# Mamba-style mixer, layer norm, grouped top-4 expert routing, shared expert

A Trainium2 kernel in raw Bass, and a series of changes to it. Each change is traced through the code, then its result is given.

The kernel first runs NT tiles of 512 tokens through a gated convolution mixer, a layer norm, a routing gate and a shared expert, with PE, ACT, DVE and Pool each running a `tile` function that overlaps tile t with routing work of tile t - 1. Pool scatters each routed row into `x_buf`, grouped by expert, and DVE builds tables that name the expert and the rows of each 128-row tile. A second loop takes these tiles four at a time (a quad), computes the expert products from high and low float32r parts, and scatters the results to `y_buf`. The four results of each token are then read into `y_in`, paired, summed with the token's row of `res` and normalised. Engines are ordered only by named semaphores with explicit counts; PSUM banks are shared by column ranges, bank 3 holding gate logits, ranks, totals and the first table.

## The inputs

The reference program's inputs, by name, type and shape:

~~~text
L0_attn_x: float32 [2, 2048, 256]
L0_attn_W_in: float32 [1024, 256]
L0_attn_conv_w: float32 [512, 1, 4]
L0_attn_conv_b: float32 [512]
L0_attn_W_x: float32 [160, 512]
L0_attn_W_dt: float32 [512, 32]
L0_attn_b_dt: float32 [512]
L0_attn_W_out: float32 [256, 512]
L0_ffn_gate_w: float32 [16, 256]
L0_ffn_gate_bias: float32 [16]
L0_ffn_Wg: float32 [16, 128, 256]
L0_ffn_Wu: float32 [16, 128, 256]
L0_ffn_Wd: float32 [16, 256, 128]
L0_ffn_Ws_g: float32 [256, 256]
L0_ffn_Ws_u: float32 [256, 256]
L0_ffn_Ws_d: float32 [256, 256]
~~~

## The kernel

This version passes the check below. Parts that the changes do not touch are left out, as marked.

~~~python
import concourse.bass as bass
from concourse import mybir
from contextlib import ExitStack
P = 128
F32 = mybir.dt.float32
F32R = mybir.dt.float32r
BF16 = mybir.dt.bfloat16
I32 = mybir.dt.int32
ALU = mybir.AluOpType
ACT = mybir.ActivationFunctionType
AX_X = mybir.AxisListType.X
EPS = 1e-5
SCALE = 2.5
TOP = 4
GROUPS_KEPT = 2
LOWEST = 3e38
RSQRT_MAGIC = float(0x5F3759DF)
NEWTON = 3
EXP_MAX = 2.0 ** 60
def mamba_moe(nc, x_tok, x_T, w_in_T, conv_w, conv_b, w_x_T, w_dt_T, b_dt, w_out_T,
              gate_w_T, gate_bias, wg_T, wu_T, wd_T, ws_g_T, ws_u_T, ws_d_T, out, seq_len):
    N, D = x_tok.shape
    DI = w_in_T.shape[1] // 2
    R = w_dt_T.shape[0]
    TAPS = conv_w.shape[2]
    E, _, I = wg_T.shape
    SH = ws_d_T.shape[0]
    T = 512
    NT = N // T
    SUB = T // P
    KD, KI, KS = D // P, DI // P, SH // P
    NG = 4
    EG = E // NG
    ROW = D + 2 * E
    HALVES = 2
    HT = NT // HALVES
    CAP = N // HALVES + P
    IDLE = E * CAP
    HALF = IDLE + P
    RING = 4
    HTILES = -(-(N // HALVES * TOP // P + E) // (SUB * RING)) * SUB * RING
    NTILES = HALVES * HTILES
    HALO = TAPS - 1
    x_buf = nc.dram_tensor("x_buf", (HALVES * HALF, ROW), F32).ap()
    y_buf = nc.dram_tensor("y_buf", (TOP * N, D), F32).ap()
    with ExitStack() as ctx:
        def sb(name, shape, dt=F32, scope=ctx):
            return scope.enter_context(nc.sbuf_tensor(name, shape, dt))
        def sem(name):
            return ctx.enter_context(nc.semaphore(name))
        psum = ctx.enter_context(nc.psum_tensor("psum", [P, 8, T], F32))
# ... lines 52 to 68 left out
        NORMED = N // HALVES // P
# ... lines 70 to 150 left out
        names = """w_in_in w_x_in w_dt_in w_out_in gate_in w_sgu_in w_sd_in consts_in
            win_h win_l wdt_h wdt_l gw_h gw_l wsgu_h wsgu_l
            ones_ready keep_one keep_ready pre_zero id_zero id_ready tri_one tri_ready before_one before_ready const_ready
            xT_in xtok_in x_hi_done x_lo_done s1_mm s1_evac halo_done conv_step tap_done conv_step_pool xc_done m_done
            wx_mm dt_hi dt_lo wdt_mm exp_done exp_clamped ln_done sp_done y_done
            wout_mm ln_in bn bn_mv norm_step x1_done x1_twice xt_mm x1T_h x1T_l
            gate_mm gate_sum gate_exp route_step sel_done rank_mm routed row_x sent
            sgu_mm ssilu h_done sd_mm res_done
            raw_in table_step table_mm table_done pad_at_done pad_ready pads_out ew_hi ew_lo ew_lo_pool
            tile_in0 tile_in1 tile_in2 tile_in3 t_mm t_h t_l gu_mm g_silu e_mul at_mm a_h a_l y_mm
            y_evac y_id_done y_sent0_0 y_sent0_1 y_sent1_0 y_sent1_1
            y_in0 y_in1 y_in2 y_in3 y_in4 y_in5 y_in6 y_in7 y_paired
            y_used0 y_used1 y_used2 y_used3 y_used4 y_used5 y_used6 y_used7 y_paired_dve y_summed
            o_bn o_agg o_norm o_ready o_done stored""".split()
        s = {n: sem(n) for n in names}
        def at_least_alone(eng, name, n):
            if isinstance(n, int):
                return at_least(eng, name, n)
            n = eng.to_reg(n)
            eng.wait_ge(s["ones_ready"], 1)
            eng.wait_ge(s[name], n)
        def at_least(eng, name, n):
            if isinstance(n, int) and n <= 0:
                return
            eng.wait_ge(s[name], n)
        TABLE_STEPS = 16
        def table_bank(h, i):
            at = (3 * SUB + 1) * E + i * HTILES
            return psum[0:1, (3, 5)[h], at:at + HTILES]
        NORM_STEPS = 4 + 3 * NEWTON
        NQ = NTILES // SUB
        def quad(j, u):
            return RING * j + u, u % RING, j + u // RING, u % 2
        def table_values(eng, table, q, most):
            return nc.values_load_multi_w_load_instructions(
                table[0:1, bass.ds(SUB * q, SUB)], engines=(eng.engine,), min_val=0, max_val=most,
                skip_runtime_bounds_check_because="the table is clamped to these bounds")[1]
        def quads_left(j):
            return RING if isinstance(j, int) and j == NB - 1 else 2 * RING
        def is_first(j, u):
            return isinstance(j, int) and j == 0 and u == 0
        HQ, HB = HTILES // SUB, HTILES // SUB // RING
        NB = HALVES * HB
        HG = HT
        assert HB > HG
        def half_of(j, u):
            return ((j if isinstance(j, int) else j.min_val) * RING + u) // HQ
        def group_of(j):
            return j - (NB - HG)
        def each_quad(eng, iteration):
# ... lines 201 to 210 left out
            body(NB - 1)
        def sums_beside(j):
            return (j if isinstance(j, int) else j.min_val) >= NB - HG
        LAG = 2
# ... lines 215 to 231 left out
        def slots_of(g):
            n = g - HG
            return [((i + SUB) if n % 2 == 0 else i, n // 2 + 1 if n % 2 == 0 else HG + n // 2 + 1) for i in range(SUB)]
        def sum_of(g, i):
            return psum[:, 2 * (g - HG) + i // 2, (i % 2) * D:(i % 2 + 1) * D]
        PART = E // 4
        gu_parts = [slice(i * PART, (i + 1) * PART) for i in range(4)]
        d_parts = [slice(0, E // 2), slice(E // 2, E)]
        GU_POOL = 4
        CONV_DVE = KI // 2
        STEPS_DVE, STEPS_POOL = HALO * CONV_DVE, HALO * (KI - CONV_DVE)
        tap_out = [sg[:, 0, :], sg[:, 1, :], sh[:, 0, :], sh[:, 1, :], zs[:, 2, :], zs[:, 3, :]]
        assert len(tap_out) == STEPS_POOL
        def tap_added(eng, t, n):
            if isinstance(t, int) and not 0 < t < NT:
                return
            at_least(eng, "conv_step_pool", STEPS_POOL * t + n)
# ... lines 249 to 251 left out
        def _(sp_):
# ... lines 253 to 295 left out
            EQ = E // SUB
# ... lines 297 to 338 left out
        def _(pool):
# ... lines 340 to 362 left out
            def conv(t):
                for n in range(STEPS_POOL):
                    c = CONV_DVE + n // HALO
                    at_least(pool, "tap_done", STEPS_POOL * (t - 1) + n + 1)
                    if n % HALO:
                        tap_added(pool, t, n)
                    nc.gpsimd.tensor_tensor(xc[:, c, :], xc[:, c, :], tap_out[n], ALU.add) \
                             .then_inc(s["conv_step_pool"], 1)
            def gate_product(t):
                for c in range(KI):
                    at_least(pool, "xc_done", KI * t + c + 1)
                    at_least(pool, "s1_evac", 2 * KI * t + KI + c + 1)
                    if c == 0:
                        at_least(pool, "wout_mm", 2 * t)
                    nc.gpsimd.tensor_tensor(m[:, c, :], xc[:, c, :], zs[:, c, :], ALU.mult).then_inc(s["m_done"], 1)
            def x_low(t):
                at_least(pool, "x_hi_done", t + 1)
                at_least(pool, "s1_mm", 2 * KI * t)
                nc.gpsimd.tensor_tensor(x_lo[:, :, :], xT[:, :, :], x_hi[:, :, :].bitcast(F32), ALU.subtract) \
                         .then_inc(s["x_lo_done"], 1)
# ... lines 383 to 385 left out
                for b in range(SUB):
                    for k in range(TOP):
                        nc.gpsimd.indirect_dma_start(
                            out=x_buf, out_offset=bass.IndirectOffsetOnAxis(ap=row_id[:, b, k:k + 1], axis=0),
                            in_=row[:, b, :], in_offset=None).then_inc(s["sent"], 16)
            x_low(0)
            gate_product(0)
            x_low(1)
            def tile(t, first=False, more=True):
                conv(t + 1)
                gate_product(t + 1)
                if more:
                    x_low(t + 2)
                if not first:
                    send(t - 1)
            tile(0, first=True)
            with pool.Fori(1, NT - 2) as t:
                tile(t)
            tile(NT - 2, more=False)
            for i in range(GU_POOL):
                r = gu_parts[i]
                if i >= len(gu_parts) // 2:
                    at_least(pool, "wout_mm", 2 * NT)
                at_least(pool, "ew_hi", i + 1)
                nc.gpsimd.tensor_tensor(ew_gu_lo[:, r, :, :], raw_gu[:, r, :, :], ew_gu_hi[:, r, :, :].bitcast(F32),
                                        ALU.subtract).then_inc(s["ew_lo_pool"], 1)
            send(NT - 2)
            send(NT - 1, row_end, row_id_end)
            def pair(g, i, u, n):
                at_least(pool, f"y_in{u}", 16 * n)
                nc.gpsimd.tensor_tensor(y_in[u][:, 0:2, :], y_in[u][:, 0:2, :], y_in[u][:, 2:4, :], ALU.add) \
                         .then_inc(s["y_paired"], 1)
            def send_results(j, u):
                q, slot, turn, par = quad(j, u)
                if sums_beside(j) and not (isinstance(j, int) and (group_of(j), u) in blocks_behind):
                    pair(group_of(j), u, u, group_of(j) + 1)
                at_least_alone(pool, "y_evac", q + 1)
                at_least_alone(pool, "y_id_done", SUB * (q + 1))
                for i in range(SUB):
                    nc.gpsimd.indirect_dma_start(
                        out=y_buf, out_offset=bass.IndirectOffsetOnAxis(ap=y_id[slot][:, i:i + 1], axis=0),
# ... lines 427 to 437 left out
        def _(pe):
            def in_proj(t, chunks):
                for j in chunks:
                    if j == 0:
                        at_least(pe, "x_hi_done", t + 1)
                        at_least(pe, "x_lo_done", t + 1)
                    at_least(pe, "s1_evac", 2 * KI * t + j - 1)
                    for k in range(KD):
                        mm = split_mm(pe, psum[:, j % 2, :], win_hi[:, k, j * P:(j + 1) * P],
                                      win_lo[:, k, j * P:(j + 1) * P], x_hi[:, k, :], x_lo[:, k, :],
                                      k == 0, k == KD - 1)
                    mm.then_inc(s["s1_mm"], 1)
# ... lines 450 to 455 left out
            def dt_out(t, chunks):
                at_least(pe, "dt_lo", t + 1)
                at_least(pe, "x1T_h", t)
                at_least(pe, "x1T_l", t)
                for c in chunks:
                    if c >= 2:
                        at_least(pe, "sp_done", KI * t + c - 1)
                    pe.matmul(psum[:, 4 + c % 2, :], wdt_hi[:, c * P:(c + 1) * P], dt[:, :], start=True, stop=False)
                    pe.matmul(psum[:, 4 + c % 2, :], wdt_lo[:, c * P:(c + 1) * P], dt[0:R, :],
                              start=False, stop=True).then_inc(s["wdt_mm"], 1)
# ... lines 466 to 473 left out
            def transposes(t):
                for b in range(SUB):
                    at_least(pe, "x1_done", SUB * t + b + 1)
                    for k in range(KD):
                        mm = pe.transpose(psum[:, 4 + k, b * P:(b + 1) * P], x1[:, b, k * P:(k + 1) * P], ident[:, :])
                mm.then_inc(s["xt_mm"], 1)
            def gate(t):
                at_least(pe, "x1T_h", t + 1)
                at_least(pe, "x1T_l", t + 1)
                at_least(pe, "gate_sum", t)
                for b in range(SUB):
                    r = slice(b * P, (b + 1) * P)
                    for k in range(KD):
                        o = psum[:, 3, b * 2 * E:(b + 1) * 2 * E]
                        pe.matmul(o, x1T_hi[:, k, r], gw_split[:, k, :], start=k == 0, stop=False)
                        mm = pe.matmul(o, x1T_lo[:, k, r], gw_split[:, k, :], start=False, stop=k == KD - 1)
                mm.then_inc(s["gate_mm"], 1)
            def shared_up(t, i):
                at_least(pe, "res_done", 2 * t)
                at_least(pe, "h_done", KS * t + i)
                for j in range(2):
                    c = slice(j * SH + i * P, j * SH + (i + 1) * P)
                    for k in range(KD):
                        mm = split_mm(pe, psum[:, 6 + j, :], wsgu_hi[:, k, c], wsgu_lo[:, k, c],
                                      x1T_hi[:, k, :], x1T_lo[:, k, :], k == 0, k == KD - 1)
                mm.then_inc(s["sgu_mm"], 1)
            def ranks(t):
                at_least(pe, "sel_done", t + 1)
                at_least(pe, "routed", t)
                for b in range(SUB):
                    o = psum[:, 3, (2 * SUB + b) * E:(2 * SUB + b + 1) * E]
                    pe.matmul(o, tri[:, :], sel16[:, b, :], start=True, stop=b == 0)
                    for q in range(b):
                        pe.matmul(o, ones[:, :], sel16[:, q, :], start=False, stop=q == b - 1)
                for b in range(SUB):
                    mm = pe.matmul(psum[:, 3, 3 * SUB * E:(3 * SUB + 1) * E], ones[:, :], sel16[:, b, :],
                                   start=b == 0, stop=b == SUB - 1)
                mm.then_inc(s["rank_mm"], 1)
            def shared_down(t):
                at_least(pe, "h_done", KS * (t + 1))
                for b in range(SUB):
                    o = psum[:, 6 + b // 2, (b % 2) * D:(b % 2 + 1) * D]
                    for c in range(KS):
                        mm = pe.matmul(o, sh[:, c, b * P:(b + 1) * P], wsd[:, c, :], start=c == 0, stop=c == KS - 1)
                    if b % 2:
                        mm.then_inc(s["sd_mm"], 1)
            def table_mm(h):
                at_least(pe, "table_step", TABLE_STEPS * (h + 1))
                for i, v in enumerate((tile_ef, tile_row)):
                    mm = pe.matmul(table_bank(h, i), v[:, :], ident[:, 0:HTILES], start=True, stop=True)
                mm.then_inc(s["table_mm"], 1)
            def tile(t, first=False, last=False):
                dt_out(t, range(0, 2))
                if not last:
                    in_proj(t + 1, range(0, KI))
                dt_out(t, range(2, KI))
                if not first:
                    shared_up(t - 1, 0)
                if not last:
                    in_proj(t + 1, range(KI, KI + 2))
                out_proj(t)
                if not last:
                    in_proj(t + 1, range(KI + 2, 2 * KI))
                if not first:
                    shared_up(t - 1, 1)
                if last:
                    table_mm(0)
                if not first and not last:
                    ranks(t - 1)
                if not last:
                    dt_in(t + 1)
                transposes(t)
                if last:
                    ranks(t - 1)
                if not first:
                    shared_down(t - 1)
                gate(t)
# ... lines 551 to 576 left out
            def turn_x(j, u):
                q, slot, turn, par = quad(j, u)
                at_least(pe, f"tile_in{slot}", 16 * SUB * (turn + 1))
                for k in range(KD):
                    at_least(pe, "t_l", KD * (q - 1) + k + 1)
                    for i in range(SUB):
                        mm = pe.transpose(psum[:, 2 + k, i * P:(i + 1) * P],
                                          tiles_in[:, slot, i, k * P:(k + 1) * P], ident[:, :])
                    mm.then_inc(s["t_mm"], 1)
            def gate_up(j, u, experts):
                q, slot, turn, par = quad(j, u)
                at_least(pe, "t_l", KD * (q + 1))
                at_least(pe, "e_mul", SUB * q)
                for i, e in enumerate(experts):
                    o = psum[:, i // 2, (i % 2) * 2 * I:(i % 2 + 1) * 2 * I]
                    r = slice(i * P, (i + 1) * P)
                    for k in range(KD):
# ... lines 594 to 596 left out
                        mm = pe.matmul(o, t_lo[par][:, k, r], w_hi, start=False, stop=k == KD - 1)
                mm.then_inc(s["gu_mm"], 1)
            def turn_act(j, u):
                q, slot, turn, par = quad(j, u)
                at_least(pe, "e_mul", SUB * (q + 1))
                at_least(pe, "a_l", q)
                for i in range(SUB):
                    mm = pe.transpose(psum[:, 4, i * P:(i + 1) * P], e_act[:, i, :], ident[:, :])
                mm.then_inc(s["at_mm"], 1)
            def down(j, u, experts):
                q, slot, turn, par = quad(j, u)
                if isinstance(q, int):
                    at_least(pe, "ew_lo", len(gu_parts) - GU_POOL + len(d_parts))
                    at_least(pe, "res_done", 2 * NT)
                at_least(pe, "a_l", q + 1)
                at_least(pe, "y_evac", q)
                for i, e in enumerate(experts):
                    o = psum[:, 6 + i // 2, (i % 2) * D:(i % 2 + 1) * D]
                    r = slice(i * P, (i + 1) * P)
# ... lines 616 to 618 left out
                    mm = pe.matmul(o, a_lo[:, r], w_hi, start=False, stop=True)
                mm.then_inc(s["y_mm"], 1)
            def iteration(j, u):
                q, left = RING * j + u, quads_left(j)
# ... lines 623 to 634 left out
                    if u == RING - 1:
                        at_least(pe, "table_done", 4)
            at_least(pe, "table_done", 2)
            at_least(pe, "routed", NT)
            turn_x(0, 0)
            turn_x(0, 1)
            at_least(pe, "ew_lo", len(gu_parts) - GU_POOL)
            at_least(pe, "ew_lo_pool", GU_POOL)
            gate_up(0, 0, tile_experts(0))
            shared_down(NT - 1)
            each_quad(pe, iteration)
            down(NB - 1, RING - 1, tile_experts(NQ - 1))
            at_least(pe, "y_evac", NQ)
            for g in range(HG, HALVES * HG):
                for i, (u, n) in enumerate(slots_of(g)):
                    at_least(pe, "y_paired", SUB * g + i + 1 - len(blocks_behind))
                    terms = (res[:, SUB * g + i, :], y_in[u][:, 0, :], y_in[u][:, 1, :])
                    for k, v in enumerate(terms):
                        mm = pe.matmul(sum_of(g, i), ident[:, :], v, start=k == 0, stop=k == len(terms) - 1)
                    mm.then_inc(s[f"y_used{u}"], 1)
        @block.scalar
        def _(act):
            A = nc.scalar.activation
            def split_x(t):
                at_least(act, "xT_in", 16 * (t + 1))
                at_least(act, "s1_mm", 2 * KI * t)
                A(x_hi[:, :, :], xT[:, :, :], ACT.Copy).then_inc(s["x_hi_done"], 1)
            def conv_in(t, chunks):
                for c in chunks:
# ... lines 664 to 668 left out
                    A(xc[:, c, :], psum[:, c % 2, :], ACT.Identity, bias=cbias[:, c:c + 1],
                      scale=taps[:, c, HALO:HALO + 1]).then_inc(s["s1_evac"], 1)
            def taps_out(t, steps):
                for n in steps:
# ... lines 673 to 676 left out
                    at_least(act, "sd_mm", 2 * (t - 2))
                    A(tap_out[n], xs[:, c, k:k + T], ACT.Copy, scale=taps[:, c, k:k + 1]).then_inc(s["tap_done"], 1)
            def silu_z(t, chunks):
                for c in chunks:
# ... lines 681 to 692 left out
            def dt_high(t):
                at_least(act, "wx_mm", t + 1)
                at_least(act, "wdt_mm", KI * t)
                A(dt[:, :], psum[0:2 * R, 2, :], ACT.Copy).then_inc(s["dt_hi"], 1)
            def exps(t, chunks):
                for c in chunks:
                    at_least(act, "wdt_mm", KI * t + c + 1)
                    at_least(act, "y_done", KI * t)
                    A(sp[:, c, :], psum[:, 4 + c % 2, :], ACT.Exp, bias=dtbias[:, c:c + 1]).then_inc(s["exp_done"], 1)
            def logs(t, chunks):
                for c in chunks:
                    at_least(act, "exp_clamped", KI * t + c + 1)
                    A(sp[:, c, :], sp[:, c, :], ACT.Ln, bias=1.0).then_inc(s["ln_done"], 1)
            def x1T_high(t):
                at_least(act, "xt_mm", t + 1)
                at_least(act, "sgu_mm", KS * t)
                A(x1T_hi[:, :, :], psum[:, 4:4 + KD, :], ACT.Copy).then_inc(s["x1T_h"], 1)
            def gate_exp(t):
                at_least(act, "gate_sum", t + 1)
                A(score[:, :, :], score[:, :, :], ACT.Exp, scale=-1.0).then_inc(s["gate_exp"], 1)
            def shared_silu(t, i):
                at_least(act, "sgu_mm", KS * t + i + 1)
                tap_added(act, t + 2, i + 1)
                A(sg[:, i, :], psum[:, 6, :], ACT.Silu).then_inc(s["ssilu"], 1)
            def copy_row(t, row=row):
                at_least(act, "x1_done", SUB * (t + 1))
                if row is not row_end:
                    at_least(act, "sent", 16 * SUB * TOP * t)
                A(row[:, :, 0:D], x1[:, :, :], ACT.Copy).then_inc(s["row_x"], 1)
                A(res[:, bass.ds(t * SUB, SUB), :], x1[:, :, :], ACT.Copy, scale=2.0).then_inc(s["x1_twice"], 1)
            def weights_high(i):
                at_least(act, "raw_in", 16 * 3 * E)
                at_least(act, "s1_mm", 2 * KI * NT)
                at_least(act, "m_done", KI * NT)
                at_least(act, "wx_mm", NT)
                A(ew_gu_hi[:, gu_parts[i], :, :], raw_gu[:, gu_parts[i], :, :], ACT.Copy).then_inc(s["ew_hi"], 1)
            def tile(t, first=False, last=False, more=True):
                exps(t, range(0, 2))
                if not last:
                    conv_in(t + 1, range(0, 1))
                logs(t, range(0, 2))
                if not last:
                    conv_in(t + 1, range(1, KI))
                exps(t, range(2, KI))
                if not last:
                    taps_out(t + 1, range(0, 1))
                logs(t, range(2, KI))
                if not last:
                    taps_out(t + 1, range(1, STEPS_POOL))
                if last:
                    weights_high(0)
                if not first:
                    shared_silu(t - 1, 0)
                if last:
                    weights_high(1)
                if not last:
                    silu_z(t + 1, range(0, 2))
                if not first:
                    copy_row(t - 1)
                if last:
                    weights_high(2)
                if not last:
                    silu_xc(t + 1)
                    silu_z(t + 1, range(2, KI))
                if not first:
                    shared_silu(t - 1, 1)
                if last:
                    weights_high(3)
                if more:
                    split_x(t + 2)
                if not last:
                    dt_high(t + 1)
                nc.scalar.preload_act_table_set("natural_log_exp_and_others")
                x1T_high(t)
                if last:
                    copy_row(t, row_end)
                gate_exp(t)
            act.wait_ge(s["w_in_in"], 16)
            A(win_hi[:, :, :], win_f, ACT.Copy).then_inc(s["win_h"], 1)
            split_x(0)
            act.wait_ge(s["consts_in"], 64)
            conv_in(0, range(KI))
            silu_z(0, range(KI))
            silu_xc(0)
            act.wait_ge(s["w_dt_in"], 32)
            A(wdt_hi[:, :], wdt_f, ACT.Copy).then_inc(s["wdt_h"], 1)
            dt_high(0)
            act.wait_ge(s["gate_in"], 16)
            A(gw_hi, gw[:, :, :], ACT.Copy).then_inc(s["gw_h"], 1)
            act.wait_ge(s["w_sgu_in"], 32)
            A(wsgu_hi[:, :, :], wsgu_f, ACT.Copy).then_inc(s["wsgu_h"], 1)
            act.wait_ge(s["win_l"], 1)
            act.wait_ge(s["wdt_l"], 1)
            act.wait_ge(s["wsgu_l"], 1)
            split_x(1)
            nc.scalar.preload_act_table_set("natural_log_exp_and_others")
            tile(0, first=True)
            tile(1)
            with act.Fori(2, NT - 2) as t:
                tile(t)
            tile(NT - 2, more=False)
# ... lines 794 to 798 left out
            for r in d_parts:
                A(ew_d_hi[:, r, :], raw_d[:, r, :], ACT.Copy).then_inc(s["ew_hi"], 1)
            def x_high(j, u, k):
                q, slot, turn, par = quad(j, u)
                at_least(act, "t_mm", KD * q + k + 1)
                at_least(act, "gu_mm", q - 1)
                A(t_hi[par][:, k, :], psum[:, 2 + k, :], ACT.Copy).then_inc(s["t_h"], 1)
            def gate_silu(j, u):
                q, slot, turn, par = quad(j, u)
# ... lines 808 to 811 left out
            def act_high(j, u):
                q, slot, turn, par = quad(j, u)
                at_least(act, "at_mm", q + 1)
                at_least(act, "y_mm", q)
                A(a_hi[:, :], psum[:, 4, :], ACT.Copy).then_inc(s["a_h"], 1)
            def result(j, u):
                q, slot, turn, par = quad(j, u)
# ... lines 819 to 822 left out
            def out_norm(k):
                first, n = norm_blocks(k)
                at_least(act, "o_ready", k + 1)
                for b in range(first, first + n):
                    g, i = b // SUB, b % SUB
                    A(res[:, b, :], sum_of(g, i) if g >= HG else res[:, b, :], ACT.Identity,
                      bias=o_shift[k % 2][:, b - first:b - first + 1],
                      scale=o_rstd[k % 2][:, b - first:b - first + 1]).then_inc(s["o_done"], 1)
                    if i == SUB - 1:
                        at_least(act, "o_done", b + 1)
# ... lines 833 to 836 left out
                if u + 2 < quads_left(j):
                    for k in range(KD):
                        x_high(j, u + 2, k)
                if not is_first(j, u):
                    result(j, u - 1)
                act_high(j, u)
            at_least(act, "ew_lo", len(gu_parts) - GU_POOL)
            at_least(act, "ew_lo_pool", GU_POOL)
            for u in range(2):
                for k in range(KD):
                    x_high(0, u, k)
            each_quad(act, iteration)
            result(NB - 1, RING - 1)
            for k in range(1 + HG):
                out_norm(k)
        @block.vector
        def _(dve):
            V = nc.vector
            def f32(ap):
                return ap.bitcast(F32)
# ... lines 857 to 871 left out
            def halo(t):
                at_least(dve, "conv_step", STEPS_DVE * t)
                at_least(dve, "conv_step_pool", STEPS_POOL * t)
                at_least(dve, "s1_evac", 2 * KI * (t - 1) + KI)
                V.tensor_scalar(xs[:, :, 0:HALO], xs[:, :, T:T + HALO], keep[:, bass.ds(t, 1)], None, ALU.mult) \
                 .then_inc(s["halo_done"], 1)
            def conv(t, chunks):
                for c in chunks:
                    for k in range(HALO):
                        n = STEPS_DVE * t + HALO * c + k
                        if k == 0:
                            at_least(dve, "s1_evac", 2 * KI * t + c + 1)
                            at_least(dve, "halo_done", t + 1)
                        elif c < CONV_DVE:
                            at_least(dve, "conv_step", n)
                        else:
                            at_least(dve, "conv_step_pool", n - STEPS_DVE)
                        V.scalar_tensor_tensor(xc[:, c, :], xs[:, c, k:k + T], taps[:, c, k:k + 1], xc[:, c, :],
                                               ALU.mult, ALU.add).then_inc(s["conv_step"] if c < CONV_DVE else s["conv_step_pool"], 1)
# ... lines 891 to 894 left out
            def clamp(t, chunks):
                for c in chunks:
                    at_least(dve, "exp_done", KI * t + c + 1)
                    V.tensor_scalar(sp[:, c, :], sp[:, c, :], EXP_MAX, None, ALU.min).then_inc(s["exp_clamped"], 1)
            def softplus(t, chunks):
                for c in chunks:
                    at_least(dve, "ln_done", KI * t + c + 1)
                    V.scalar_tensor_tensor(sp[:, c, :], psum[:, 4 + c % 2, :], dtbias[:, c:c + 1], sp[:, c, :],
                                           ALU.add, ALU.max).then_inc(s["sp_done"], 1)
                for c in chunks:
                    at_least(dve, "sp_done", KI * t + c + 1)
                    at_least(dve, "m_done", KI * t + c + 1)
                    V.tensor_tensor(m[:, c, :], m[:, c, :], sp[:, c, :], ALU.mult).then_inc(s["y_done"], 1)
            def layer_norm(t):
# ... lines 909 to 927 left out
                for b in range(SUB):
                    V.tensor_scalar(x1[:, b, :], x1[:, b, :], mv[:, b, 0:1], rstd[:, b:b + 1],
                                    ALU.subtract, ALU.mult).then_inc(s["x1_done"], 1)
            def x1T_low(t):
                at_least(dve, "x1T_h", t + 1)
                V.tensor_tensor(x1T_lo[:, :, :], psum[:, 4:4 + KD, :], f32(x1T_hi[:, :, :]), ALU.subtract) \
                 .then_inc(s["x1T_l"], 1)
            def shared_act(t, i):
                at_least(dve, "ssilu", KS * t + i + 1)
                tap_added(dve, t + 2, KS + i + 1)
                at_least(dve, "sd_mm", 2 * t)
                V.tensor_tensor(sh[:, i, :], sg[:, i, :], psum[:, 7, :], ALU.mult).then_inc(s["h_done"], 1)
# ... lines 940 to 947 left out
            STEPS = 45
            def step(ins, t, wait=True, alone=False):
                done[0] += 1
                ins.then_inc(s["route_step"], 1)
                if wait:
                    (at_least_alone if alone else at_least)(dve, "route_step", STEPS * t + done[0])
            def flat(ap):
                return ap.rearrange("p b e -> p (b e)")
            def route(t):
                done[0] = 0
                dve.wait_ge(s["gate_mm"], t + 1)
                V.tensor_reduce(score[:, :, :], psum[:, 3, 0:2 * SUB * E].rearrange("p (b i e) -> p b e i", i=2, e=E),
                                axis=AX_X, op=ALU.add).then_inc(s["gate_sum"], 1)
                dve.wait_ge(s["gate_exp"], t + 1)
                step(V.tensor_scalar(flat(sfc[:, :, :]), flat(score[:, :, :]), 1.0, None, ALU.add), t)
                step(V.reciprocal(flat(score[:, :, :]), flat(sfc[:, :, :])), t)
                step(V.tensor_tensor(sfc[:, :, :], score[:, :, :],
                                     gbias[:, :].unsqueeze(1).to_broadcast([P, SUB, E]), ALU.add), t)
                grp = flat(sfc[:, :, :]).rearrange("p (g j k) -> p g j k", j=2, k=2)
                mx, mn = (v[:, :, :, :].rearrange("p b g k -> p (b g) k") for v in (pmx, pmn))
                step(V.tensor_tensor(mx, grp[:, :, 0, :], grp[:, :, 1, :], ALU.max), t, False)
                step(V.tensor_tensor(mn, grp[:, :, 0, :], grp[:, :, 1, :], ALU.min), t)
                step(V.tensor_tensor(g1[:, :], mx[:, :, 0], mx[:, :, 1], ALU.max), t, False)
                step(V.tensor_tensor(g2[:, :], mx[:, :, 0], mx[:, :, 1], ALU.min), t, False)
                step(V.tensor_tensor(g3[:, :], mn[:, :, 0], mn[:, :, 1], ALU.max), t)
                step(V.tensor_tensor(g2[:, :], g2[:, :], g3[:, :], ALU.max), t)
                step(V.tensor_tensor(gsc[:, :], g1[:, :], g2[:, :], ALU.add), t)
            def pick(t):
                gs = gsc[:, :].rearrange("p (b g) -> p b g", g=NG)
                one, other = (gs.unsqueeze(a).to_broadcast([P, SUB, NG, NG]) for a in (3, 2))
                ca, cb = (v[:, :, :, :] for v in (cmp_a, cmp_b))
                step(V.tensor_tensor(ca, other, one, ALU.is_gt), t, False)
                step(V.tensor_tensor(cb, other, one, ALU.is_equal), t)
                step(V.tensor_tensor(cb, cb, before[:, :, :].unsqueeze(1).to_broadcast([P, SUB, NG, NG]), ALU.mult), t)
                step(V.tensor_tensor(ca, ca, cb, ALU.add), t)
                step(V.tensor_reduce(g1[:, :], ca.rearrange("p b g k -> p (b g) k"), axis=AX_X, op=ALU.add), t)
                step(V.tensor_scalar(gkeep[:, :], g1[:, :], float(GROUPS_KEPT), None, ALU.is_lt), t)
                step(V.tensor_scalar(gpen[:, :], gkeep[:, :], 1.0, LOWEST, ALU.subtract, ALU.mult), t, False)
                pk = picked[:, :, :].rearrange("p b (g j) -> p (b g) j", j=EG)
                sf = sfc[:, :, :].rearrange("p b (g j) -> p (b g) j", j=EG)
                step(V.tensor_tensor(pk, sf, gkeep[:, :].unsqueeze(2).to_broadcast([P, SUB * NG, EG]), ALU.mult), t)
                step(V.tensor_tensor(pk, pk, gpen[:, :].unsqueeze(2).to_broadcast([P, SUB * NG, EG]), ALU.add),
                     t, alone=True)
                for b in range(SUB):
                    step(V.max(top8[:, b, :], picked[:, b, :]), t, b == SUB - 1)
# ... lines 993 to 1034 left out
            def table(h):
                n = [h * TABLE_STEPS]
                def then(ins):
                    n[0] += 1
                    ins.then_inc(s["table_step"], 1)
                    dve.wait_ge(s["table_step"], n[0])
                c = counts[:, h * (HT + 1) + HT, :]
                V.tensor_copy(pad_at[:, h * E:(h + 1) * E], c[0:1, :]).then_inc(s["pad_at_done"], 1)
                at_least(dve, "table_mm", h)
                then(V.scalar_tensor_tensor(ntile, c, -float(h * HALF), region[:, :], ALU.add, ALU.subtract))
# ... lines 1045 to 1057 left out
                then(V.tensor_scalar(tile_row[:, :], tile_row[:, :], float(IDLE), float(h * HALF), ALU.min, ALU.add))
                assert n[0] == TABLE_STEPS * (h + 1), n[0]
            def table_out(h):
                at_least(dve, "table_mm", h + 1)
                for i, v in enumerate((tile_e, tile_at)):
                    V.tensor_copy(v[:, h * HTILES:(h + 1) * HTILES], table_bank(h, i)).then_inc(s["table_done"], 1)
            def weights_low(i):
                at_least(dve, "ew_hi", i + 1)
                at_least(dve, "wout_mm", 2 * NT)
                r = gu_parts[i]
                V.tensor_tensor(ew_gu_lo[:, r, :, :], raw_gu[:, r, :, :], f32(ew_gu_hi[:, r, :, :]), ALU.subtract) \
                 .then_inc(s["ew_lo"], 1)
            def tile(t, first=False, last=False, more=True):
                if not last:
                    halo(t + 1)
                if not first:
                    route(t - 1)
                clamp(t, range(0, 2))
                if not first:
                    pick(t - 1)
                softplus(t, range(0, 2))
                if not last:
                    conv(t + 1, range(0, 1))
                clamp(t, range(2, KI))
                softplus(t, range(2, KI))
                if not last:
                    conv(t + 1, range(1, 2))
                if not first:
                    shared_act(t - 1, 0)
                    if last:
                        table(0)
                    if not last:
                        choose(t - 1)
                layer_norm(t)
                if not first:
                    shared_act(t - 1, 1)
                    if last:
                        table_out(0)
                        choose(t - 1)
                    place(t - 1)
                if not last:
                    dt_low(t + 1)
                x1T_low(t)
                if not first:
                    residual(t - 1)
            dve.wait_ge(s["win_h"], 1)
            V.tensor_tensor(win_lo[:, :, :], win_f, f32(win_hi[:, :, :]), ALU.subtract).then_inc(s["win_l"], 1)
            V.memset(keep[:, :], 1.0).then_inc(s["keep_one"], 1)
            V.memset(xs[:, :, T:T + HALO], 0.0).then_inc(s["keep_one"], 1)
# ... lines 1107 to 1118 left out
            dve.wait_ge(s["wdt_h"], 1)
            V.tensor_tensor(wdt_lo[:, :], wdt_f[0:R, :], f32(wdt_hi[0:R, :]), ALU.subtract).then_inc(s["wdt_l"], 1)
            dt_low(0)
            dve.wait_ge(s["gw_h"], 1)
            V.tensor_tensor(gw_lo, gw[:, :, :], f32(gw_hi), ALU.subtract).then_inc(s["gw_l"], 1)
            dve.wait_ge(s["wsgu_h"], 1)
            V.tensor_tensor(wsgu_lo[:, :, :], wsgu_f, f32(wsgu_hi[:, :, :]), ALU.subtract).then_inc(s["wsgu_l"], 1)
            dve.wait_ge(s["before_ready"], 1)
            dve.wait_ge(s["const_ready"], 5)
            dve.wait_ge(s["pre_zero"], 3 + len(ends))
            tile(0, first=True)
            tile(1)
            with dve.Fori(2, NT - 2) as t:
                tile(t)
            tile(NT - 2, more=False)
            tile(NT - 1, last=True, more=False)
            for i in range(GU_POOL, len(gu_parts)):
                weights_low(i)
            route(NT - 1)
            shared_act(NT - 1, 0)
            pick(NT - 1)
            choose(NT - 1, row_end)
            shared_act(NT - 1, 1)
            place(NT - 1, row_id_end)
            def tile_experts(q):
                return table_values(dve, tile_e, q, E - 1)
            def x_low(j, u, k):
                q, slot, turn, par = quad(j, u)
                at_least(dve, "t_h", KD * q + k + 1)
                V.tensor_tensor(t_lo[par][:, k, :], psum[:, 2 + k, :], f32(t_hi[par][:, k, :]), ALU.subtract) \
                 .then_inc(s["t_l"], 1)
# ... lines 1150 to 1165 left out
            def act_low(j, u):
                q, slot, turn, par = quad(j, u)
                at_least(dve, "a_h", q + 1)
                V.tensor_tensor(a_lo[:, :], psum[:, 4, :], f32(a_hi[:, :]), ALU.subtract).then_inc(s["a_l"], 1)
            def block_sum(g, i, u, n):
                x2 = res[:, bass.ds(SUB * g + i, 1), :].squeeze(1)
                y = y_in[u]
                if isinstance(g, int) and (g, i) in blocks_behind:
                    at_least(dve, f"y_in{u}", 16 * n)
                    V.tensor_tensor(y[:, 0:2, :], y[:, 0:2, :], y[:, 2:4, :], ALU.add).then_inc(s["y_paired_dve"], 1)
                    at_least(dve, "y_paired_dve", blocks_behind.index((g, i)) + 1)
                else:
                    at_least(dve, "y_paired", SUB * g + i + 1)
                V.tensor_tensor(y[:, 0, :], y[:, 0, :], y[:, 1, :], ALU.add).then_inc(s["y_summed"], 1)
                at_least(dve, "y_summed", SUB * g + i + 1)
                V.tensor_tensor(x2, x2, y[:, 0, :], ALU.add).then_inc(s[f"y_used{u}"], 1)
                at_least_alone(dve, f"y_used{u}", n)
                V.bn_stats(o_stats[:, bass.ds(SUB * g + i, 1), :].squeeze(1), x2).then_inc(s["o_bn"], 1)
            def norm(k):
# ... lines 1185 to 1195 left out
                inverse_root(o_var[:, 0:n], o_neg_half[:, 0:n], o_half_bits[:, 0:n], rstd, o_newton[:, 0:n],
                             "o_norm", steps + 1)
                V.scalar_tensor_tensor(shift, o_mv[:, 0:n, 0], -1.0, rstd, ALU.mult, ALU.mult) \
                 .then_inc(s["o_ready"], 1)
            def iteration(j, u):
                experts = weigh(j, u)
                if is_first(j, u):
                    table(1)
                if u + 2 < quads_left(j):
                    for k in range(KD):
                        x_low(j, u + 2, k)
                if is_first(j, u):
                    residual(NT - 1)
                act_low(j, u)
                result_rows(j, u, experts)
                if isinstance(j, int) and j == 0:
                    if u == RING - 1:
                        table_out(1)
                for g, i in block_beside(j, u):
                    block_sum(g, i, i, g + 1)
            def down_low(i):
                at_least(dve, "ew_hi", len(gu_parts) + i + 1)
                r = d_parts[i]
                V.tensor_tensor(ew_d_lo[:, r, :], raw_d[:, r, :], f32(ew_d_hi[:, r, :]), ALU.subtract) \
                 .then_inc(s["ew_lo"], 1)
            down_low(0)
            for u in range(2):
                for k in range(KD):
                    x_low(0, u, k)
            down_low(1)
            each_quad(dve, iteration)
# ... lines 1227 to 1236 left out
_ORDER = ("x_tok x_T w_in_T conv_w conv_b w_x_T w_dt_T b_dt w_out_T gate_w_T gate_bias "
          "wg_T wu_T wd_T ws_g_T ws_u_T ws_d_T").split()
def kernel(L0_attn_x, L0_attn_W_in, L0_attn_conv_w, L0_attn_conv_b, L0_attn_W_x, L0_attn_W_dt, L0_attn_b_dt,
# ... lines 1240 to 1269 left out
    for name in _ORDER:
        a = np.ascontiguousarray(laid[name])
        arrays[f"in_{name}"] = a
        args.append(nc.dram_tensor(f"in_{name}", a.shape, mb.dt.from_np(a.dtype), kind="ExternalInput").ap())
    out = nc.dram_tensor("out_dram", x.shape, mb.dt.from_np(x.dtype), kind="ExternalOutput").ap()
# ... lines 1275 to 1278 left out
~~~

## The check

Each version is built for the chip and then run in the instruction-level simulator with its race detector on. The run must end, and the outputs must be finite and agree with the reference within bounds. A version can fail by a data race (a PSUM bank conflict among them), a semaphore race, a deadlock, NaN or inf, wrong values, a read of memory that it has not written, or a refusal by the build. The simulator fills memory that was never written with NaN and refuses most reads of bytes that still belong to an earlier tile.

## Change 1, to the kernel above

~~~diff
--- before.py
+++ after.py
@@ -156,7 +156,7 @@
             wout_mm ln_in bn bn_mv norm_step x1_done x1_twice xt_mm x1T_h x1T_l
             gate_mm gate_sum gate_exp route_step sel_done rank_mm routed row_x sent
             sgu_mm ssilu h_done sd_mm res_done
-            raw_in table_step table_mm table_done pad_at_done pad_ready pads_out ew_hi ew_lo ew_lo_pool
+            raw_in table_step table_mm table_done pad_at_done pad_ready pads_out ew_hi ew_gu_low ew_d_low
             tile_in0 tile_in1 tile_in2 tile_in3 t_mm t_h t_l gu_mm g_silu e_mul at_mm a_h a_l y_mm
             y_evac y_id_done y_sent0_0 y_sent0_1 y_sent1_0 y_sent1_1
             y_in0 y_in1 y_in2 y_in3 y_in4 y_in5 y_in6 y_in7 y_paired
@@ -237,7 +237,6 @@
         PART = E // 4
         gu_parts = [slice(i * PART, (i + 1) * PART) for i in range(4)]
         d_parts = [slice(0, E // 2), slice(E // 2, E)]
-        GU_POOL = 4
         CONV_DVE = KI // 2
         STEPS_DVE, STEPS_POOL = HALO * CONV_DVE, HALO * (KI - CONV_DVE)
         tap_out = [sg[:, 0, :], sg[:, 1, :], sh[:, 0, :], sh[:, 1, :], zs[:, 2, :], zs[:, 3, :]]
@@ -389,8 +388,8 @@
                             out=x_buf, out_offset=bass.IndirectOffsetOnAxis(ap=row_id[:, b, k:k + 1], axis=0),
                             in_=row[:, b, :], in_offset=None).then_inc(s["sent"], 16)
             x_low(0)
+            x_low(1)
             gate_product(0)
-            x_low(1)
             def tile(t, first=False, more=True):
                 conv(t + 1)
                 gate_product(t + 1)
@@ -402,13 +401,13 @@
             with pool.Fori(1, NT - 2) as t:
                 tile(t)
             tile(NT - 2, more=False)
-            for i in range(GU_POOL):
+            for i in range(len(gu_parts)):
                 r = gu_parts[i]
                 if i >= len(gu_parts) // 2:
                     at_least(pool, "wout_mm", 2 * NT)
                 at_least(pool, "ew_hi", i + 1)
                 nc.gpsimd.tensor_tensor(ew_gu_lo[:, r, :, :], raw_gu[:, r, :, :], ew_gu_hi[:, r, :, :].bitcast(F32),
-                                        ALU.subtract).then_inc(s["ew_lo_pool"], 1)
+                                        ALU.subtract).then_inc(s["ew_gu_low"], 1)
             send(NT - 2)
             send(NT - 1, row_end, row_id_end)
             def pair(g, i, u, n):
@@ -606,7 +605,7 @@
             def down(j, u, experts):
                 q, slot, turn, par = quad(j, u)
                 if isinstance(q, int):
-                    at_least(pe, "ew_lo", len(gu_parts) - GU_POOL + len(d_parts))
+                    at_least(pe, "ew_d_low", len(d_parts))
                     at_least(pe, "res_done", 2 * NT)
                 at_least(pe, "a_l", q + 1)
                 at_least(pe, "y_evac", q)
@@ -638,8 +637,7 @@
             at_least(pe, "routed", NT)
             turn_x(0, 0)
             turn_x(0, 1)
-            at_least(pe, "ew_lo", len(gu_parts) - GU_POOL)
-            at_least(pe, "ew_lo_pool", GU_POOL)
+            at_least(pe, "ew_gu_low", len(gu_parts))
             gate_up(0, 0, tile_experts(0))
             shared_down(NT - 1)
             each_quad(pe, iteration)
@@ -773,6 +771,7 @@
             act.wait_ge(s["consts_in"], 64)
             conv_in(0, range(KI))
             silu_z(0, range(KI))
+            split_x(1)
             silu_xc(0)
             act.wait_ge(s["w_dt_in"], 32)
             A(wdt_hi[:, :], wdt_f, ACT.Copy).then_inc(s["wdt_h"], 1)
@@ -784,7 +783,6 @@
             act.wait_ge(s["win_l"], 1)
             act.wait_ge(s["wdt_l"], 1)
             act.wait_ge(s["wsgu_l"], 1)
-            split_x(1)
             nc.scalar.preload_act_table_set("natural_log_exp_and_others")
             tile(0, first=True)
             tile(1)
@@ -840,8 +838,7 @@
                 if not is_first(j, u):
                     result(j, u - 1)
                 act_high(j, u)
-            at_least(act, "ew_lo", len(gu_parts) - GU_POOL)
-            at_least(act, "ew_lo_pool", GU_POOL)
+            at_least(act, "ew_gu_low", len(gu_parts))
             for u in range(2):
                 for k in range(KD):
                     x_high(0, u, k)
@@ -1061,12 +1058,6 @@
                 at_least(dve, "table_mm", h + 1)
                 for i, v in enumerate((tile_e, tile_at)):
                     V.tensor_copy(v[:, h * HTILES:(h + 1) * HTILES], table_bank(h, i)).then_inc(s["table_done"], 1)
-            def weights_low(i):
-                at_least(dve, "ew_hi", i + 1)
-                at_least(dve, "wout_mm", 2 * NT)
-                r = gu_parts[i]
-                V.tensor_tensor(ew_gu_lo[:, r, :, :], raw_gu[:, r, :, :], f32(ew_gu_hi[:, r, :, :]), ALU.subtract) \
-                 .then_inc(s["ew_lo"], 1)
             def tile(t, first=False, last=False, more=True):
                 if not last:
                     halo(t + 1)
@@ -1132,8 +1123,6 @@
                 tile(t)
             tile(NT - 2, more=False)
             tile(NT - 1, last=True, more=False)
-            for i in range(GU_POOL, len(gu_parts)):
-                weights_low(i)
             route(NT - 1)
             shared_act(NT - 1, 0)
             pick(NT - 1)
@@ -1217,7 +1206,7 @@
                 at_least(dve, "ew_hi", len(gu_parts) + i + 1)
                 r = d_parts[i]
                 V.tensor_tensor(ew_d_lo[:, r, :], raw_d[:, r, :], f32(ew_d_hi[:, r, :]), ALU.subtract) \
-                 .then_inc(s["ew_lo"], 1)
+                 .then_inc(s["ew_d_low"], 1)
             down_low(0)
             for u in range(2):
                 for k in range(KD):
~~~

The change drops `GU_POOL` and `weights_low`, renames the low-part semaphores `ew_gu_low` and `ew_d_low`, and moves `split_x(1)` before `silu_xc(0)` and `x_low(1)` before `gate_product(0)`. Two things are to be checked: whether `split_x(1)` and `x_low(1)` can complete without anything that `silu_xc(0)` or `gate_product(0)` produces, and whether every wait on the two new semaphores matches the increments of the parts it guards.

`split_x(1)` waits `xT_in` for 32 and `s1_mm` for 2 * KI. PE's last chunk of tile 0, j = 2 * KI - 1, waits `s1_evac` for 2 * KI - 2, fed by `conv_in(0, range(KI))` and `silu_z(0, range(KI))`, both ahead of `split_x(1)` on ACT. The old contents of `xT` are read by `split_x(0)` and `x_low(0)`, also ahead. `x_low(1)` waits `x_hi_done` 2, from `split_x(1)`, and the same `s1_mm`, which also guards `x_hi` and `x_lo` against PE's reads. None of these counts is raised by `silu_xc(0)`, which feeds `xc_done`, or by `gate_product(0)`, which feeds `m_done`. The move also takes `split_x(1)` ahead of ACT's waits on `win_l`, `wdt_l` and `wsgu_l`; these do not guard `x_hi`, since `split_x(0)` writes it before them too.

`GU_POOL` was 4 and `len(gu_parts)` is 4, so the removed DVE loop `range(GU_POOL, len(gu_parts))` had no trip. Pool raises `ew_gu_low` four times, and PE before `gate_up` and ACT before `x_high` wait for 4. `down_low(0)` and `down_low(1)` raise `ew_d_low` twice, and `down` waits `len(d_parts)` = 2. Each count is reached only when all its parts are written.

Verdict: it passes the check.

Result: the version passed the check.

## Change 2, to the kernel above

~~~diff
--- before.py
+++ after.py
@@ -160,7 +160,7 @@
             tile_in0 tile_in1 tile_in2 tile_in3 t_mm t_h t_l gu_mm g_silu e_mul at_mm a_h a_l y_mm
             y_evac y_id_done y_sent0_0 y_sent0_1 y_sent1_0 y_sent1_1
             y_in0 y_in1 y_in2 y_in3 y_in4 y_in5 y_in6 y_in7 y_paired
-            y_used0 y_used1 y_used2 y_used3 y_used4 y_used5 y_used6 y_used7 y_paired_dve y_summed
+            y_used0 y_used1 y_used2 y_used3 y_used4 y_used5 y_used6 y_used7 y_summed
             o_bn o_agg o_norm o_ready o_done stored""".split()
         s = {n: sem(n) for n in names}
         def at_least_alone(eng, name, n):
@@ -417,7 +417,7 @@
                          .then_inc(s["y_paired"], 1)
             def send_results(j, u):
                 q, slot, turn, par = quad(j, u)
-                if sums_beside(j) and not (isinstance(j, int) and (group_of(j), u) in blocks_behind):
+                if sums_beside(j):
                     pair(group_of(j), u, u, group_of(j) + 1)
                 at_least_alone(pool, "y_evac", q + 1)
                 at_least_alone(pool, "y_id_done", SUB * (q + 1))
@@ -647,7 +647,7 @@
             at_least(pe, "y_evac", NQ)
             for g in range(HG, HALVES * HG):
                 for i, (u, n) in enumerate(slots_of(g)):
-                    at_least(pe, "y_paired", SUB * g + i + 1 - len(blocks_behind))
+                    at_least(pe, "y_paired", SUB * g + i + 1)
                     terms = (res[:, SUB * g + i, :], y_in[u][:, 0, :], y_in[u][:, 1, :])
                     for k, v in enumerate(terms):
                         mm = pe.matmul(sum_of(g, i), ident[:, :], v, start=k == 0, stop=k == len(terms) - 1)
@@ -1170,12 +1170,7 @@
             def block_sum(g, i, u, n):
                 x2 = res[:, bass.ds(SUB * g + i, 1), :].squeeze(1)
                 y = y_in[u]
-                if isinstance(g, int) and (g, i) in blocks_behind:
-                    at_least(dve, f"y_in{u}", 16 * n)
-                    V.tensor_tensor(y[:, 0:2, :], y[:, 0:2, :], y[:, 2:4, :], ALU.add).then_inc(s["y_paired_dve"], 1)
-                    at_least(dve, "y_paired_dve", blocks_behind.index((g, i)) + 1)
-                else:
-                    at_least(dve, "y_paired", SUB * g + i + 1)
+                at_least(dve, "y_paired", SUB * g + i + 1)
                 V.tensor_tensor(y[:, 0, :], y[:, 0, :], y[:, 1, :], ALU.add).then_inc(s["y_summed"], 1)
                 at_least(dve, "y_summed", SUB * g + i + 1)
                 V.tensor_tensor(x2, x2, y[:, 0, :], ALU.add).then_inc(s[f"y_used{u}"], 1)
~~~

The change removes the DVE path for `blocks_behind` together with `y_paired_dve`, so that Pool's `pair` adds the halves of every block. Two things are to be checked: whether the `y_paired` counts awaited in `block_sum` and on PE match the order in which `pair` handles the blocks, and whether Pool's added `y_in` waits inside `send_results` never depend on sends queued behind them.

For the last HG values of j, `send_results(j, u)` now always issues `pair(group_of(j), u, u, group_of(j) + 1)`. With j ascending and u from 0 to 3, that is one `y_paired` increment per block in the order of SUB * g + i. Each Q7 core takes its instructions first in, first out, so a count of SUB * g + i + 1 means block (g, i) is added. `block_sum` waits that count. For g >= HG, Pool's sequence has gained `len(blocks_behind)` increments ahead of these blocks, and PE's wait has dropped the same subtraction.

`pair` waits `y_in{u}` for 16 * (g + 1), the count the removed DVE branch awaited. Blocks with g < HG belong to the first half, whose quads fill iterations 0 to HB - 1 by `half_of`. As NB = 2 * HB and `assert HB > HG` holds, iteration NB - HG lies beyond HB, so that half's sends all precede the first `pair`. Slot `y_in[u]` last held block (g - 1, u); its `block_sum` needs the `pair` issued four quads earlier. Both sources lie ahead of the wait.

Verdict: it passes the check.

Result: the version passed the check.

## Change 3, on top of change 1

~~~diff
--- before.py
+++ after.py
@@ -175,7 +175,7 @@
             eng.wait_ge(s[name], n)
         TABLE_STEPS = 16
         def table_bank(h, i):
-            at = (3 * SUB + 1) * E + i * HTILES
+            at = (2 * SUB + 1) * E + i * HTILES
             return psum[0:1, (3, 5)[h], at:at + HTILES]
         NORM_STEPS = 4 + 3 * NEWTON
         NQ = NTILES // SUB
@@ -237,6 +237,7 @@
         PART = E // 4
         gu_parts = [slice(i * PART, (i + 1) * PART) for i in range(4)]
         d_parts = [slice(0, E // 2), slice(E // 2, E)]
+        GU_POOL = 4
         CONV_DVE = KI // 2
         STEPS_DVE, STEPS_POOL = HALO * CONV_DVE, HALO * (KI - CONV_DVE)
         tap_out = [sg[:, 0, :], sg[:, 1, :], sh[:, 0, :], sh[:, 1, :], zs[:, 2, :], zs[:, 3, :]]
@@ -388,8 +389,8 @@
                             out=x_buf, out_offset=bass.IndirectOffsetOnAxis(ap=row_id[:, b, k:k + 1], axis=0),
                             in_=row[:, b, :], in_offset=None).then_inc(s["sent"], 16)
             x_low(0)
+            gate_product(0)
             x_low(1)
-            gate_product(0)
             def tile(t, first=False, more=True):
                 conv(t + 1)
                 gate_product(t + 1)
~~~

The change starts `table_bank` at `(2 * SUB + 1) * E`, defines `GU_POOL` again without a use, and puts Pool's `gate_product(0)` back before `x_low(1)`. Two things are to be checked: whether `table_mm(0)` through `table_out(0)` is ordered against every `ranks` write and read of the shared bank 3 columns, and whether `gate_product(0)` can finish without waiting on anything that follows `x_low(1)`.

E is 16, so the two tables of half 0 now start at column 144 of bank 3 and overlie ranks (128–191) and totals (192–207). PE runs `table_mm(0)` in the last tile after `table_step` reaches 16. DVE raises that in `table(0)`, behind `place(NT - 3)` of the previous tile in its in-order queue, so the old ranks have been read. The next rank writer, `ranks(NT - 2)`, stands after `table_mm(0)` on PE and waits `sel_done` NT - 1. DVE's last tile calls `table_out(0)` before `choose(t - 1)`, so the tables are copied out before these selections exist. `gate` keeps to 0–127, and no accumulation group is open across `table_mm(0)`. `table_bank(1, i)` lies in bank 5, where no ranks are.

`gate_product(0)` waits `xc_done` up to KI, `s1_evac` up to 2 * KI, and `wout_mm` 0, which returns at once. On ACT `silu_xc(0)` follows `split_x(1)`, which waits `xT_in` of tile 1 and `s1_mm` of tile 0. `x_low(1)` feeds `x_lo_done` 2, awaited by `in_proj(1, ...)`, a later tile. `GU_POOL` is read nowhere.

Verdict: it passes the check.

Result: the version passed the check.
